# Two-layer graph message passing with relation weights and an edge MLP

A Trainium2 kernel in raw Bass, and a series of changes to it. Each change is traced through the code, then its result is given.

The kernel checks on chip whether the edge lists fit its windowed scheme and branches on `fits`; otherwise a general scattered path runs. On the fast path GPSIMD gathers table rows for one group of 1024 edges at a time into the eight slots of `rows`. In layer 0 PE reads a slot in `sum_slots` and raises `slots_summed`; in layer 1 DVE reads it in `add_rows` and raises `pre_added`. Those two counts, together with the DMA counts `rows_in`, `batch_in` and `p_stored`, order each gather of the loops `turn_of_rows` and `turn_of_groups` against the readers of its slot. After each group of the loops `turn_of_rows` and `turn_of_groups` GPSIMD also clears the buffer `spacer` and counts that on `spaced`, which it waits on before the next group.

## The inputs

The reference program's inputs, by name, type and shape:

~~~text
x: float32 [12500, 64]
src: int32 [212500]
dst: int32 [212500]
edge_attr_8: float32 [212500, 8]
edge_type_16: int32 [212500]
L0_gnn_weight: float32 [16, 64, 64]
L1_gnn_W1: float32 [136, 64]
L1_gnn_b1: float32 [64]
L1_gnn_W2: float32 [64, 64]
L1_gnn_b2: float32 [64]
~~~

## The kernel

This version passes the check below. Parts that the changes do not touch are left out, as marked.

~~~python
import concourse.bass as bass
import concourse.mybir as mybir
from concourse.alu_op_type import AluOpType as ALU
from contextlib import ExitStack
def gnn_kernel(nc, x, src, dst, edge_attr, edge_type, rel_weight, w1, b1, w2, b2, out):
    fp32, i32 = mybir.dt.float32, mybir.dt.int32
    ACT = mybir.ActivationFunctionType
    X = mybir.AxisListType.X
    ENG = mybir.EngineType
    P = 128
    N, D = x.shape
    E, F = edge_attr.shape
    R = rel_weight.shape[0]
    T = 8
    GE = T * P
    G = -(-E // GE)
    LAST = E - GE
    DUP = GE * (G - 1) - LAST
    SKIP = DUP // P
    HG = G // 2
    U = 8
    V = 4
    B = 4
    NIT = G // U
# ... lines 25 to 28 left out
    NP = G // 2
    T2 = T // 2
    Q = 2 * T2
    CP, CI = 120, 4
    CN = CP * CI
    NC = NIT - 1
    LP, LI = 125, 4
    LN0 = NC * CN
    NCOL = NC * CI + LI
    AC = 4
    NA = NC // AC + 2
    KA = D + 1
    ACCN = N + P
    BP = 125
    NT = E // P
    AHEAD = U
    EG = 6
    NWL = 2 + 4 + T + 4
    GB = G + B
    PG = 2
    NK = NA + EG // PG
    FAR = float(1 << 20)
    DONE = 2
    EVEN = (HG - 1) // 16 * 16
    IDS = 16 * 4
    assert PG * T == AC * CI and U - EG == PG and EG < U and G % U == 0 and G % 2 == 0 and LN0 + LP * LI == N and 0 < DUP and NC % AC == 1 and U == 8
    ctx = ExitStack()
    with ctx:
        def sb(name, shape, dt):
            return ctx.enter_context(nc.sbuf_tensor(name, shape, dt))
        def sem(name):
            return ctx.enter_context(nc.semaphore(name))
        def dram(name, shape, dt):
            return nc.dram_tensor(name, shape, dt, kind="Internal").ap()
        h_table = dram("h_table", (N, D), fp32)
        p_table = dram("p_table", (N, D), fp32)
        q_table = dram("q_table", (N + P, D), fp32)
        SROWS = P * (-(-(N + P) // P))
        sums0 = dram("sums0", (SROWS, KA), fp32)
        sums1 = dram("sums1", (SROWS, KA), fp32)
        acc = sb("acc", [P, ACCN], fp32)
        xs = sb("xs", [P, NCOL, D], fp32)
        src_tab = sb("src_tab", [P, G, T], i32)
        key0 = sb("key0", [P, G + 1, T], fp32)
        key1 = sb("key1", [P, GB, T], fp32)
        key_w = sb("key_w", [P, GB], fp32)
        head_rel = sb("head_rel", [HG, 2, T], fp32)
        head_f = sb("head_f", [HG, 2, P], fp32)
        base_row = sb("base_row", [1, G], i32)
        heads_i = sb("heads_i", [Q, NP, 2], i32)
        heads_f = sb("heads_f", [Q, NP, 2], fp32)
        key_p = sb("key_p", [P, NP, 2], fp32)
        place = sb("place", [P, 2, 2 * W1], fp32)
        nodes_t = sb("nodes_t", [P, 2 * D], fp32)
        spread = sb("spread", [Q, P], fp32)
        spread_first = sb("spread_first", [Q, P], fp32)
        slot_row_i = sb("slot_row_i", [1, P], i32)
        slot_row = sb("slot_row", [1, P], fp32)
        idx = sb("idx", [P, U, T], i32)
        spacer = sb("spacer", [P, T * D], fp32)
        rows = sb("rows", [P, U, T, D], fp32)
        onehot = sb("onehot", [P, 2, T, C0], fp32)
        slots = sb("slots", [P, 2, R, P], fp32)
        relus = sb("relus", [P, 2, T, KA], fp32)
        q_blk = sb("q_blk", [P, 2, T * D], fp32)
        z_blk = sb("z_blk", [P, T * D], fp32)
        z_slot = sb("z_slot", [P, U, KA], fp32)
        blocks = sb("blocks", [P, T], fp32)
        one_row = sb("one_row", [1, P], fp32)
        b1_row = sb("b1_row", [1, 2, 2, D], fp32)
        attr = sb("attr", [P, U, T * F], fp32)
        attr_t = sb("attr_t", [2 * T * F, U // 2, P], fp32)
        q_win = sb("q_win", [P, V, D], fp32)
        stage = sb("stage", [P, LP * LI], fp32)
        xc = sb("xc", [P, LI, D], fp32)
        sq = sb("sq", [P, LI, D], fp32)
        h = sb("h", [P, LI, D], fp32)
        h_t = sb("h_t", [P, LI // 2, LP], fp32)
        pq_out = sb("pq_out", [P, 2, LI, D], fp32)
        stat = sb("stat", [P, 4, LI], fp32)
        stat_a = sb("stat_a", [P, NK, 4, AC * CI], fp32)
        first_src = sb("first_src", [EG * T, P], i32)
        first_f = sb("first_f", [EG * T, P], fp32)
        ident = sb("ident", [P, P], fp32)
        iota_i = sb("iota_i", [P, C0], i32)
        iota_f = sb("iota_f", [P, C0], fp32)
        zero = sb("zero", [P, 1], fp32)
        ones = sb("ones", [P, 1], fp32)
        eps = sb("eps", [P, 1], fp32)
        zrows = sb("zrows", [P, D], fp32)
        w_types = sb("w_types", [P, R, 2 * D], fp32)
        w_attr = sb("w_attr", [2 * T * F, T, D], fp32)
        again = sb("again", [P, DUP], fp32)
        limit_i = sb("limit_i", [HG, 2], i32)
        limit = sb("limit", [HG, 2], fp32)
        w1ab = sb("w1ab", [P, 2, 2 * D], fp32)
        w2b = sb("w2b", [KA, D], fp32)
        extremes = sb("extremes", [P, 6], fp32)
        flag = sb("flag", [1, 1], i32)
        def edge_list(n, dt):
            v = acc[0:HG, n * 2 * GE:(n + 1) * 2 * GE]
            return (v.bitcast(i32) if dt == i32 else v).rearrange("g (a e) -> g a e", a=2)
        dst_i, src_i, typ_i = edge_list(0, i32), edge_list(1, i32), edge_list(2, i32)
        off0 = edge_list(3, i32)
        src_f, key0_g, key1_g = edge_list(1, fp32), edge_list(4, fp32), edge_list(2, fp32)
        flat_oh = onehot[:].rearrange("p a b c -> p (a b c)")
        of_group = flat_oh.rearrange("p (k u c) -> p k u c", k=4, u=U)
        oh1, oh1_t, placer, placer_t = (of_group[:, k] for k in range(4))
        relu_rows = relus[:].rearrange("p b t k -> p b (t k)")[:, :, 0:T * D]
        PW = AC * CI
        ring = lambda v, n: v[:, n * PW * D:(n + 1) * PW * D].rearrange("p (i d) -> p i d", d=D)
        xc_a = [ring(flat_oh, n) for n in range(4)] + [rows[:, EG:U].rearrange("p u t d -> p (u t) d")]
        XR = len(xc_a)
# ... lines 142 to 160 left out
        ps = ctx.enter_context(nc.psum_tensor("ps", [P, 8, 512], fp32))
# ... lines 162 to 167 left out
        pre_ps = ps_all[:, 0:2 * 512].rearrange("p (b c) -> p b c", b=2)
        z_ps = ps[:, 2, :]
        turn_ps = ps[:, 3, :]
        q_ps = ps[:, 4, 0:D]
        zw_ps = ps[0:KA, 5, 0:W1N]
        attrt_ps = ps[:, 6, 0:P]
        class Nodes:
            def __init__(self, p, n, at, pq_at):
                self.p, self.n = p, n
                bank, pq_bank = ps[:, at, :], ps[:, pq_at, :]
                self.x = bank[0:p, 0:n * D].rearrange("p (i d) -> p i d", d=D)
                self.ht = bank[:, n * D:n * D + n // 2 * P].rearrange("k (i p) -> k i p", p=P)[:, :, 0:p]
                self.pq = pq_bank[0:p, 0:2 * n * D].rearrange("p (i m) -> p i m", m=2 * D)
                self.out = self.x
                self.stage = stage[:, 0:p * n].rearrange("k (p i) -> k i p", i=n)
        chunk_nodes, last_nodes = Nodes(CP, CI, 7, 7), Nodes(LP, LI, 0, 1)
        ids_in = [sem(f"ids_in_{k}") for k in range(3)]
        x_in = [sem(f"x_in_{k}") for k in range(NA)]
        weights_in = sem("weights_in")
        base_in = sem("base_in")
        consts_made = sem("consts_made")
        pool_chain = sem("pool_chain")
        dve_chain = sem("dve_chain")
        heads_spread = sem("heads_spread")
        weights_copied = sem("weights_copied")
        src_float = sem("src_float")
        offsets_made = sem("offsets_made")
        keys_made = sem("keys_made")
        bad_made = sem("bad_made")
        bad_summed = sem("bad_summed")
        flag_made = sem("flag_made")
        prep_turned = sem("prep_turned")
        prep_copied = sem("prep_copied")
        centered_a = sem("centered_a")
        squared_a = sem("squared_a")
        var_made_a = sem("var_made_a")
        std_made_a = sem("std_made_a")
        rstd_made_a = sem("rstd_made_a")
        first_in = sem("first_in")
        first_float = sem("first_float")
        first_turned = sem("first_turned")
        first_idx = sem("first_idx")
        zero_made = sem("zero_made")
        acc_cleared = sem("acc_cleared")
        h_made_a = sem("h_made_a")
        h_stored = [sem(f"h_stored_{b}") for b in range(XR)]
        blocks_cleared = sem("blocks_cleared")
        batch_in = [sem(f"batch_in_{k}") for k in range(U // B)]
        rows_in = [sem(f"rows_in_{u}") for u in range(U)]
        spaced = sem("spaced")
        onehot0 = sem("onehot0")
        slots_summed = sem("slots_summed")
        slots_copied = sem("slots_copied")
        heads_in = sem("heads_in")
        heads_float = sem("heads_float")
        key_turned = sem("key_turned")
        key_copied = sem("key_copied")
        typed = sem("typed")
        nodes_copied = sem("nodes_copied")
        place_made = sem("place_made")
        placed = sem("placed")
        window_added = sem("window_added")
        layer0_summed = sem("layer0_summed")
        staged = sem("staged")
        turned = sem("turned")
        x_added = sem("x_added")
        x_added_sum = sem("x_added_sum")
        rstd_made = sem("rstd_made")
        centered = sem("centered")
        squared = sem("squared")
        var_made = sem("var_made")
        std_made = sem("std_made")
        h_made = sem("h_made")
        h_turned = sem("h_turned")
        ht_copied = sem("ht_copied")
        pq_made = sem("pq_made")
        pq_copied = sem("pq_copied")
        p_stored = sem("p_stored")
        q_stored = sem("q_stored")
        q_in = [sem(f"q_in_{u}") for u in range(V)]
        attr_in = [sem(f"attr_in_{h}") for h in range(U // B)]
        tail_in = sem("tail_in")
        onehot1 = sem("onehot1")
        placer1 = sem("placer1")
        onehots_turned = sem("onehots_turned")
        onehots_copied = sem("onehots_copied")
        q_picked = sem("q_picked")
        q_spread = sem("q_spread")
        z_masked = sem("z_masked")
        z_slotted = sem("z_slotted")
        z_placed = sem("z_placed")
        group_turned = sem("group_turned")
        turn_copied = sem("turn_copied")
        pre_made = sem("pre_made")
        pre_added = sem("pre_added")
        relu_made = sem("relu_made")
        z_made = sem("z_made")
        z_added = sem("z_added")
        layer1_summed = sem("layer1_summed")
# ... lines 267 to 276 left out
            def __init__(self, eng, s, wait=None):
                self.eng, self.s, self.at, self.n = eng, s, 0, 0
                self.wait = wait or (lambda eng, s, value: eng.wait_ge(s, value))
            def __call__(self, ins):
                self.n += 1
                ins.then_inc(self.s, 1)
                self.wait(self.eng, self.s, self.at + self.n)
            def enter(self, i, k):
                self.before = self.at + self.n
                self.at, self.n, self.k = self.before + i * k, 0, k
            def leave(self, turns):
                assert self.n == self.k, (self.n, self.k)
                self.at, self.n = self.before + turns * self.k, 0
        def group_rows(v):
            spans = ((0, HG * GE), (HG * GE, (HG + EVEN) * GE), ((HG + EVEN) * GE, (G - 1) * GE), (LAST, E))
            return [v[a:b].rearrange("(g e) -> g e", e=GE) for a, b in spans]
        def back(it, u, n):
            return (it if u >= n else it - 1), (u - n) % U
        def on(it, u, n):
            return (it if u + n < U else it + 1), (u + n) % U
        def wait_apart(eng, s, value):
            eng.wait_ge(s, value)
            eng.sem_inc(waited[eng.engine], 1)
        def node_rows(v, c):
            if isinstance(c, int) and c == NC:
                return v[LN0:N, :].rearrange("(p i) d -> p i d", i=LI)
            return v[0:LN0, :].rearrange("(c p i) d -> c p i d", p=CP, i=CI)[bass.ds(c, 1)].rearrange("c p i d -> p (c i) d")
# ... lines 304 to 316 left out
        def by_chunk(v, k):
            return v if k == NA - 1 else v.rearrange("p (c i) d -> p c i d", i=CI)
        def all_chunks(eng, chunk):
            with eng.Fori(0, NC) as c:
                chunk(c, chunk_nodes)
# ... lines 322 to 325 left out
            def tile(t, first):
                for v, to in ((src, s_src), (dst, s_dst), (edge_type, s_typ)):
                    sp.dma_start(to, v[bass.ds(first, P)].rearrange("(p a) -> p a", a=1)).then_inc(sc["ids", n], 16)
                sp.dma_start(s_attr[:, 0:F], edge_attr[bass.ds(first, P), :]).then_inc(sc["ids", n], 16)
# ... lines 330 to 375 left out
        def scattered_products(pe, n):
# ... lines 377 to 396 left out
            tile(NT)
            pe.sem_inc(sc["back_turned", n], 1)
            with pe.Fori(0, N // BP) as i:
                pe.wait_ge(sc["back_in", n], 16 * (i + 1))
                wait_apart(pe, sc["back_copied", n], i + 1)
                pe.transpose(ps[0:KA, 5, 0:BP], s_back[0:BP, :], ident[0:BP, 0:BP]).then_inc(sc["back_turned", n], 1)
        def scattered_sums(dve, n):
            chain = Chain(dve, sc["chain", n])
            chain(dve.memset(acc[:], 0.0))
            dve.sem_inc(sc["cleared", n], 1)
            dve.wait_ge(sc["consts", n], 6)
            chain(dve.tensor_copy(s_spare, s_spare_i))
            def tile(t, valid):
                dve.wait_ge(sc["ids", n], 64 * (t + 1))
                chain(dve.tensor_copy(s_dstf, s_dst))
                dve.sem_inc(sc["dst_float", n], 1)
                dve.wait_ge(sc["turned", n], t + 1)
                chain(dve.tensor_scalar(s_eq, ps[:, 0, 0:P], s_dstf, None, ALU.is_equal))
# ... lines 415 to 440 left out
            tile(NT, s_tail)
            dve.sem_inc(sc["back_copied", n], 1)
            with dve.Fori(0, N // BP) as i:
                dve.wait_ge(sc["back_turned", n], i + 2)
# ... lines 445 to 447 left out
        def _(sp):
            def load_edges(v, to, s):
                for part, rows_of in zip(group_rows(v), (to[:, 0, :], to[0:EVEN, 1, :], to[EVEN:HG - 1, 1, :], to[HG - 1:HG, 1, :])):
                    sp.dma_start(rows_of, part).then_inc(s, 16)
            def load_x(k):
                p, cols, rows_of = piece(k)
                sp.dma_start(by_chunk(xs[0:p, cols, :], k), rows_of(x)).then_inc(x_in[k], 16)
# ... lines 455 to 480 left out
            sp.dma_start(q_table[N:N + P, :], zrows[:]).then_inc(q_stored, 16)
            sp.sem_inc(p_stored, 16)
            def store_pq(c, nodes):
                wait_apart(sp, pq_copied, c + 2)
# ... lines 485 to 490 left out
            with sp.If(fits > 0):
                def batch(it, k):
                    g = it * U + k * B
                    wait_apart(sp, slots_summed, 2 * (g + B))
                    sp.dma_start(idx[:, k * B:(k + 1) * B, :], src_tab[:, bass.ds(g, B), :]).then_inc(batch_in[k], 16)
                sp.wait_ge(prep_copied, 4)
# ... lines 497 to 502 left out
                for k in range(U // B):
                    sp.wait_ge(slots_summed, 2 * (AHEAD + G - U + (k + 1) * B))
                    sp.dma_start(idx[:, k * B:(k + 1) * B, :], src_tab[:, k * B:(k + 1) * B, :]).then_inc(batch_in[k], 16)
                store_pq(NC - 1, chunk_nodes)
# ... lines 507 to 512 left out
            def store_out(c, nodes):
                wait_apart(sp, out_added, c + 2)
                cols = slice(NC * CI, NCOL) if nodes is last_nodes else bass.ds(c * CI, CI)
                sp.dma_start(node_rows(out, c), xs[0:nodes.p, cols, :]).then_inc(out_stored, 16)
            sp.wait_ge(base_in, IDS)
            sp.wait_ge(q_stored, 16 * (NC + 2))
            with sp.If(fits > 0):
                def attr_of(edges):
                    return edge_attr[edges, :].rearrange("(g t p) f -> p (g t) f", p=P, t=T)
                def attr_rows(a, b):
                    return attr[:, a:b, :].rearrange("p u (t f) -> p (u t) f", t=T)
                def load_attr(g, k):
                    sp.dma_start(attr_rows(k * B, (k + 1) * B), attr_of(bass.ds(g * GE, B * GE))).then_inc(attr_in[k], 16)
# ... lines 526 to 530 left out
                def load_idx(g, k):
                    sp.dma_start(idx[:, k * B:(k + 1) * B, :], src_tab[:, bass.ds(g, B), :]).then_inc(batch_in[k], 16)
# ... lines 533 to 538 left out
                def pairs(it, ahead=2):
                    for u in range(1, U, 2):
                        g = it * U + u
                        if ahead or u < V:
                            wait_apart(sp, pre_added, AHEAD + g + 1)
                            load_q(g + V - 1, (u + V - 1) % V)
                        if u % B == B - 1 and (ahead or u < B):
# ... lines 546 to 568 left out
            sp.wait_ge(out_stored, 16 * (NC + 1))
        @block.gpsimd
        def _(pool):
            for v in (ident[:], again[:], spread[:], spread_first[:]):
                pool.memset(v, 0.0).then_inc(pool_chain, 1)
            pool.memset(blocks[:], 1.0).then_inc(pool_chain, 1)
            pool.wait_ge(pool_chain, 5)
            pool.affine_select(out=blocks[:], in_=blocks[:], compare_op=ALU.is_ge, fill=0.0, base=0,
                               pattern=[[-W0, T]], channel_multiplier=1).then_inc(pool_chain, 1)
            pool.affine_select(out=ident[:], in_=ident[:], compare_op=ALU.not_equal, fill=1.0, base=0,
                               pattern=[[-1, P]], channel_multiplier=1).then_inc(consts_made, 1)
            pool.iota(iota_i[:], pattern=[[1, C0]], base=0, channel_multiplier=0).then_inc(consts_made, 1)
            pool.wait_ge(pool_chain, 6)
            pool.affine_select(out=blocks[:], in_=blocks[:], compare_op=ALU.is_ge, fill=0.0, base=W0 - 1,
                               pattern=[[W0, T]], channel_multiplier=-1).then_inc(consts_made, 1)
            pool.memset(one_row[:], 1.0).then_inc(consts_made, 1)
            pool.memset(zrows[:], 0.0).then_inc(consts_made, 1)
            pool.affine_select(out=again[:], in_=again[:], compare_op=ALU.not_equal, fill=FAR, base=-(HG - 1),
                               pattern=[[0, DUP]], channel_multiplier=1).then_inc(consts_made, 1)
            pool.iota(limit_i[:], pattern=[[HG, 2]], base=-DONE, channel_multiplier=1).then_inc(consts_made, 1)
            by_head = lambda v: v.rearrange("q (h w) -> q h w", w=W0)
            pool.affine_select(out=by_head(spread[:]), in_=by_head(spread[:]), compare_op=ALU.not_equal, fill=1.0, base=0,
                               pattern=[[-1, Q], [0, W0]], channel_multiplier=1).then_inc(consts_made, 1)
            by_first = lambda v: v.rearrange("q (h w) -> q h w", h=2)
            pool.affine_select(out=by_first(spread_first[:]), in_=by_first(spread_first[:]), compare_op=ALU.not_equal, fill=-1.0, base=0,
                               pattern=[[-T2, 2], [0, P // 2]], channel_multiplier=1).then_inc(consts_made, 1)
            pool.iota(by_first(slot_row_i[:]), pattern=[[P, 2], [1, P // 2]], base=0, channel_multiplier=0).then_inc(consts_made, 1)
            pool.wait_ge(consts_made, 10)
            def gather(table, u, t, s, of=None):
                at = idx[:, u, t:t + 1] if of is None else src_tab[:, of, t:t + 1]
                pool.indirect_dma_start(rows[:, u, t, :], None, table,
                                        bass.IndirectOffsetOnAxis(ap=at, axis=0)).then_inc(s, 16)
            pool.wait_ge(first_idx, 1)
            for u in range(EG):
                for t in range(T):
                    gather(x, u, t, rows_in[u])
            pool.wait_ge(flag_made, 1)
            fits = pool.value_load(flag[0:1, 0:1], min_val=0, max_val=1)
            for b in range(XR):
                pool.wait_ge(h_stored[b], 16 * len(range(b, NA, XR)))
            with pool.If(fits > 0):
                pool.wait_ge(prep_copied, 4)
                for u in range(EG, U):
                    for t in range(T):
                        gather(h_table, u, t, rows_in[u], of=u)
                for u in range(U):
                    pool.wait_ge(slots_summed, 2 * (AHEAD + u + 1))
                    for t in range(T):
                        gather(h_table, u, t, rows_in[u], of=U + u)
                pool.sem_inc(spaced, 1)
                def turn_of_rows(it, last=False):
                    for u in range(U):
                        wait_apart(pool, spaced, (it - 2) * U + u + 1)
                        if u % B == 0:
                            wait_apart(pool, batch_in[u // B], 16 * (it - 1))
                        wait_apart(pool, slots_summed, 2 * AHEAD + 2 * (it * U + u - 2))
                        for t in range(SKIP if last and u == U - 1 else 0, T):
                            gather(h_table, u, t, rows_in[u])
                        pool.memset(spacer[:], 0.0).then_inc(spaced, 1)
                with pool.Fori(2, NIT - 1) as it:
                    turn_of_rows(it)
                turn_of_rows(NIT - 1, last=True)
            with pool.Else():
                pool.wait_ge(h_made_a, NK)
                scattered_gathers(pool, 0)
            with pool.If(fits > 0):
                def turn_of_groups(it, last=False):
                    for u in range(U):
                        wait_apart(pool, spaced, (NIT - 2 + it) * U + u + 1)
                        if u == 0:
                            wait_apart(pool, p_stored, 16 * (NC + 2))
                        if u % B == 0:
                            wait_apart(pool, batch_in[u // B], 16 * (it + NIT - 1))
                        wait_apart(pool, pre_added, it * U + u + AHEAD - 2)
                        for j in range(SKIP if last and u == U - 1 else 0, T):
                            gather(p_table, u, j, rows_in[u])
                        pool.memset(spacer[:], 0.0).then_inc(spaced, 1)
                with pool.Fori(0, NIT - 1) as it:
                    turn_of_groups(it)
                turn_of_groups(NIT - 1, last=True)
            with pool.Else():
                pool.wait_ge(p_stored, 16 * (NC + 2))
                pool.wait_ge(q_stored, 16 * (NC + 2))
                scattered_gathers(pool, 1)
        @block.scalar
        def _(act):
            act.sem_inc(relu_made, AHEAD)
            act.sem_inc(pq_copied, 1)
            act.wait_ge(blocks_cleared, 2)
            loads = [(w_types[h * D:(h + 1) * D, :, h * D:(h + 1) * D], rel_weight.rearrange("r k m -> k r m")) for h in range(2)]
            loads += [(w1ab[half * D:(half + 1) * D, half, a * D:(a + 1) * D], w1[a * D:(a + 1) * D, :])
                      for half in range(2) for a in range(2)]
            loads += [(w_attr[j * F:(j + 1) * F, j, :], w1[2 * D:2 * D + F, :]) for j in range(T)]
            loads += [(b1_row[:, i, 1, :], b1.rearrange("(a m) -> a m", a=1)) for i in range(2)]
            loads += [(w2b[0:D, :], w2), (w2b[D:KA, :], b2.rearrange("(a m) -> a m", a=1))]
            assert len(loads) == NWL
            def load_weights(k):
                for to, v in loads[k * NWL // (NA - 1):(k + 1) * NWL // (NA - 1)]:
                    act.dma_start(to, v).then_inc(weights_in, 16)
            def copy_table(n):
                table, a, half = (src_tab, key0, key1)[n // 4], n // 2 % 2, n % 2
                act.wait_ge(prep_turned, n + 1)
                act.copy(table[:, a * HG:(a + 1) * HG, half * 4:half * 4 + 4].rearrange("p g t -> p t g"),
                         ps[:, n % 4, 0:4 * HG].rearrange("p (t g) -> p t g", g=HG)).then_inc(prep_copied, 1)
            def norm(k, first, end):
                if k < end:
                    p, n, _, xcv, sqv = normed(k)
                    act.wait_ge(centered_a, k + 1)
                    if k > NA:
                        act.wait_ge(var_made_a, k)
                    act.activation(sqv, xcv, ACT.Square).then_inc(squared_a, 1)
                if k > first:
                    p, n = normed(k - 1)[0:2]
                    act.wait_ge(var_made_a, k)
                    act.activation(stat_a[0:p, k - 1, 2, 0:n], stat_a[0:p, k - 1, 1, 0:n], ACT.Sqrt, bias=eps[0:p, :], scale=1.0 / D).then_inc(std_made_a, 1)
            for k in range(NA + 1):
                norm(k, 0, NA)
                if 1 <= k < NA:
                    load_weights(k - 1)
                if k == NA - 1:
                    act.wait_ge(ids_in[1], IDS)
                    act.copy(src_f, src_i).then_inc(src_float, 1)
            for n in range(4):
                copy_table(n)
            def clear(n):
                act.copy(acc[:, n * 2 * GE:(n + 1) * 2 * GE], zero[:].broadcast_to([P, 2 * GE])).then_inc(acc_cleared, 1)
# ... lines 695 to 707 left out
            def stage_sums(c, nodes):
                act.wait_ge(turned, c + 1)
                act.copy(stage[0:D, 0:nodes.p * nodes.n],
                         acc[0:D, (slice(LN0, N) if nodes is last_nodes else bass.ds(c * CN, CN))]).then_inc(staged, 1)
            def square_rows(c, nodes):
                p, n = nodes.p, nodes.n
                act.wait_ge(centered, c + 1)
                act.activation(sq[0:p, 0:n], xc[0:p, 0:n], ACT.Square).then_inc(squared, 1)
            def take_root(c, nodes):
                p, n = nodes.p, nodes.n
                act.wait_ge(var_made, c + 1)
                act.activation(stat[0:p, 2, 0:n], stat[0:p, 1, 0:n], ACT.Sqrt, bias=eps[0:p, :], scale=1.0 / D).then_inc(std_made, 1)
            def copy_ht(c, nodes):
                p, n = nodes.p, nodes.n
                act.wait_ge(h_turned, c + 2)
                act.wait_ge(pq_made, c + 1)
                act.copy(h_t[:, 0:n // 2, 0:p], nodes.ht).then_inc(ht_copied, 1)
# ... lines 725 to 735 left out
            def chunk_pq(c, nodes):
                for part in (stage_sums, square_rows, take_root, copy_ht, copy_pq):
                    part(c, nodes)
            act.wait_ge(flag_made, 1)
            fits = act.value_load(flag[0:1, 0:1], min_val=0, max_val=1)
            with act.If(fits > 0):
                def group(it, u):
                    g = it * U + u
                    m = it * (U // 2) + u // 2
                    if u % 2 == 0:
                        act.wait_ge(typed, AHEAD + m - 1)
                    for half in range(2):
                        act.wait_ge(slots_summed, 2 * AHEAD + 2 * g + half + 1)
                        t = slice(half * T2 // 2, (half + 1) * T2 // 2)
                        to = slots[:, u // 2 % 2].rearrange("p r (b t w) -> p b t r w", b=2, t=T2)[:, u % 2, t]
                        act.copy(to, slot_ps[:, u % 2, t, :].rearrange("p t (r w) -> p t r w", w=W0)).then_inc(slots_copied, 1)
                def copy_nodes(m):
                    act.wait_ge(typed, AHEAD + m + 1)
                    act.copy(nodes_t[:], nodes_ps).then_inc(nodes_copied, 1)
                act.wait_ge(key_turned, 1)
# ... lines 756 to 760 left out
                def turn_of_groups(it, last=False):
                    for u in range(U):
                        group(it, u)
                        if u % 2 == 0:
                            copy_nodes(it * (U // 2) + u // 2 - 1)
                        if u == 4:
                            act.wait_ge(window_added, AHEAD + it * U + DONE)
                            stage_sums(it - 1, chunk_nodes)
                        if u == 5:
                            square_rows(it - 1, chunk_nodes)
                        if u == 6:
                            take_root(it - 1, chunk_nodes)
                        if u == 7 and not last:
                            copy_ht(it - 1, chunk_nodes)
                            copy_pq(it - 1, chunk_nodes)
# ... lines 776 to 791 left out
            def chunk_out(c, nodes):
                act.wait_ge(out_made, c + 1)
                act.copy(stage[0:KA, 0:nodes.p * nodes.n],
                         acc[0:KA, (slice(LN0, N) if nodes is last_nodes else bass.ds(c * CN, CN))]).then_inc(out_staged, 1)
            with act.If(fits > 0):
                def copy_attr(it, u):
                    act.wait_ge(group_turned, AHEAD + it * (U // 2) + u // 2 + 1)
                    act.copy(attr_t[:, u // 2, :], attrt_ps).then_inc(turn_copied, 1)
                def copy_onehots(to, n, k):
                    act.wait_ge(onehots_turned, n)
                    act.copy(to[:, k * B:(k + 1) * B, :].rearrange("p u c -> p (u c)"), turn_ps).then_inc(onehots_copied, 1)
                def copy_relu(it, u):
                    act.wait_ge(pre_added, AHEAD + it * U + u + 1)
                    act.activation(relu_rows[:, u % 2, :], presum[:, u % 2, 0:T * D], ACT.Relu).then_inc(relu_made, 1)
                def step(it, u, first=False):
# ... lines 807 to 819 left out
                with act.Fori(1, NIT) as it:
                    for u in range(U):
                        step(it, u)
                        if u == 5:
                            act.wait_ge(z_added, AHEAD + it * U + DONE)
                            chunk_out(it - 1, chunk_nodes)
                copy_relu(NIT - 1, U - 1)
# ... lines 827 to 833 left out
        def _(dve):
# ... lines 835 to 841 left out
            chain(dve.memset(w_attr[:], 0.0))
            dve.sem_inc(blocks_cleared, 1)
            dve.memset(key0[:, G, :], FAR)
            dve.memset(key1[:, G:GB, :], FAR)
            dve.memset(key_w[:, G:GB], FAR)
            dve.memset(relus[:, :, :, D:KA], 1.0)
            dve.sem_inc(out_added, 1)
            dve.wait_ge(first_in, 16)
            dve.tensor_copy(first_f[:], first_src[:]).then_inc(first_float, 1)
# ... lines 851 to 853 left out
            def check_edges():
# ... lines 855 to 871 left out
                for col, op, bound in ((1, ALU.is_lt, 0.0), (2, ALU.is_gt, float(W1N - W0)), (3, ALU.is_lt, 0.0), (4, ALU.is_lt, 0.0)):
                    chain(dve.scalar_tensor_tensor(out=bad, in0=e[:, col:col + 1], scalar=bound, in1=bad, op0=op, op1=ALU.add))
                dve.sem_inc(bad_made, 1)
            def norm(k, first, end):
                if k < end:
# ... lines 877 to 912 left out
            def again_far(key):
                v = key[lo:HG, 1, 0:DUP]
                dve.tensor_tensor(v, v, again[lo:HG, :], ALU.add).then_inc(keys_made, 1)
# ... lines 916 to 927 left out
            def make_onehot0(g, b):
                dve.wait_ge(slots_summed, 2 * AHEAD + 2 * g - 2)
                dve.tensor_tensor(onehot[:, b], key0[:, bass.ds(g, 1), :].rearrange("p a (t c) -> p (a t) c", c=1).broadcast_to([P, T, C0]),
                                  iota_ps.rearrange("p (a c) -> p a c", a=1).broadcast_to([P, T, C0]), ALU.is_equal).then_inc(onehot0, 1)
# ... lines 932 to 949 left out
            def sum_squares(c, nodes):
                p, n = nodes.p, nodes.n
                dve.wait_ge(squared, c + 1)
                dve.tensor_reduce(stat[0:p, 1, 0:n], sq[0:p, 0:n], X, ALU.add).then_inc(var_made, 1)
# ... lines 954 to 961 left out
            def chunk_pq(c, nodes):
                for part in (add_sums, sum_squares, make_h):
                    part(c, nodes)
# ... lines 965 to 967 left out
            with dve.If(fits > 0):
                dve.sem_inc(window_added, AHEAD)
                dve.memset(acc[:, 2 * 2 * GE:3 * 2 * GE], 0.0)
                dve.memset(acc[:, 4 * 2 * GE:5 * 2 * GE], 0.0)
# ... lines 972 to 974 left out
                def add_windows(m):
# ... lines 976 to 979 left out
                    for b in range(2):
                        window = acc[0:D, bass.ds(bases[b], W1)]
                        if b == 1:
                            dve.wait_ge(window_added, AHEAD + 2 * m + 1)
                        dve.tensor_tensor(window, window, win_ps[:, b * W1:(b + 1) * W1], ALU.add).then_inc(window_added, 1)
                def make_place(m):
                    dve.tensor_tensor(place[:], key_p[:, bass.ds(m, 1), :].rearrange("p a (h c) -> p (a h) c", c=1).broadcast_to([P, 2, 2 * W1]),
                                      iota_ps.rearrange("p (a c) -> p a c", a=1).broadcast_to([P, 2, 2 * W1]), ALU.is_equal).then_inc(place_made, 1)
# ... lines 988 to 1004 left out
                add_windows(NP - 1)
                dve.wait_ge(window_added, AHEAD + G)
                dve.sem_inc(layer0_summed, 1)
            with dve.Else():
                dve.wait_ge(acc_cleared, 4)
                scattered_sums(dve, 0)
                dve.sem_inc(layer0_summed, 1)
                all_chunks(dve, chunk_pq)
            chunk_pq(NC, last_nodes)
            def chunk_out(c, nodes):
                xv = xs[0:nodes.p, (slice(NC * CI, NCOL) if nodes is last_nodes else bass.ds(c * CI, CI)), :]
                dve.wait_ge(out_made, c + 2)
                dve.tensor_tensor(xv, xv, nodes.out, ALU.add).then_inc(out_added, 1)
            dve.wait_ge(staged, NC + 1)
            with dve.If(fits > 0):
                dve.sem_inc(pre_added, AHEAD)
                def make_onehots(m, k):
                    dve.tensor_tensor(oh1[:, k * B:(k + 1) * B, :].rearrange("p u (t w) -> p (u t) w", w=W0),
                                      key1[:, bass.ds(m * B, B), :].rearrange("p u (t w) -> p (u t) w", w=1).broadcast_to([P, B * T, W0]),
                                      iota_f[:, 0:W0].rearrange("p (a w) -> p a w", a=1).broadcast_to([P, B * T, W0]), ALU.is_equal).then_inc(onehot1, 1)
                def make_placers(m, k):
                    dve.tensor_tensor(placer[:, k * B:(k + 1) * B, :],
                                      key_w[:, bass.ds(m * B, B)].rearrange("p (u c) -> p u c", c=1).broadcast_to([P, B, P]),
                                      iota_f[:, 0:P].rearrange("p (a c) -> p a c", a=1).broadcast_to([P, B, P]), ALU.is_equal).then_inc(placer1, 1)
                def count_edges(n, k):
                    dve.wait_ge(onehots_copied, n)
                    dve.tensor_reduce(z_slot[:, k * B:(k + 1) * B, D], oh1_t[:, k * B:(k + 1) * B, :], X, ALU.add)
                def add_rows(it, u):
                    dve.wait_ge(pre_made, AHEAD + it * U + u + 1)
                    skipped = (isinstance(it, int) and it == NIT - 1) + 1 if u == U - 1 else 0
                    dve.wait_ge(rows_in[u], 16 * T * (NIT + it + 1) - 16 * SKIP * skipped)
                    dve.tensor_tensor(presum[:, u % 2, 0:T * D], pre_ps[:, u % 2, :], rows[:, u].rearrange("p t d -> p (t d)"), ALU.add).then_inc(pre_added, 1)
                by_tile = lambda v: v.rearrange("p (t d) -> p t d", d=D)
                own_tile = blocks[:].rearrange("p (t a) -> p t a", a=1).broadcast_to([P, T, D])
                def mask_z(it, u):
                    dve.wait_ge(z_made, AHEAD + it * U + u + 1)
                    dve.tensor_tensor(by_tile(z_blk[:]), by_tile(z_ps), own_tile, ALU.mult).then_inc(z_masked, 1)
                def reduce_z(it, u):
                    dve.wait_ge(z_masked, it * U + u + 1)
                    dve.tensor_reduce(z_slot[:, u, 0:D], z_blk[:].rearrange("p (t d) -> p d t", d=D), X, ALU.add).then_inc(z_slotted, 1)
# ... lines 1045 to 1052 left out
                def spread_q(it, u):
                    dve.wait_ge(q_picked, it * U + u + 1)
                    dve.tensor_tensor(by_tile(q_blk[:, u % 2, :]), q_ps.rearrange("p (a d) -> p a d", a=1).broadcast_to([P, T, D]),
                                      own_tile, ALU.mult).then_inc(q_spread, 1)
# ... lines 1057 to 1079 left out
                make_placers(0, 0)
                dve.memset(acc[:], 0.0).then_inc(z_added, AHEAD)
                for u in range(U):
                    step(0, u, first=True)
# ... lines 1084 to 1094 left out
                add_window(NIT - 1, U - 1)
                dve.wait_ge(z_added, AHEAD + G)
                dve.sem_inc(layer1_summed, 1)
            with dve.Else():
                scattered_sums(dve, 1)
                dve.sem_inc(layer1_summed, 1)
                all_chunks(dve, chunk_out)
            chunk_out(NC, last_nodes)
        @block.tensor
        def _(pe):
            for s, n in ((slots_summed, 2 * AHEAD), (typed, AHEAD), (pre_made, AHEAD), (z_made, AHEAD), (group_turned, AHEAD),
                         (turned, 1), (h_turned, 1), (pq_made, 1), (out_made, 1)):
                pe.sem_inc(s, n)
            pe.wait_ge(consts_made, 1)
            pe.wait_ge(first_float, 1)
# ... lines 1110 to 1157 left out
            def chunk_pq(c, nodes):
                turn_sums(c, nodes)
                turn_h(c, nodes)
                multiply_h(c, nodes)
# ... lines 1162 to 1165 left out
            with pe.If(fits > 0):
# ... lines 1167 to 1170 left out
                def sum_slots(g, it, u, first):
# ... lines 1172 to 1176 left out
                    pe.wait_ge(onehot0, g + 1)
                    pe.wait_ge(rows_in[u], 16 * T * (it + 1) - (16 * SKIP if isinstance(g, int) and g == G - 1 else 0))
                    for t in range(T):
                        last = pe.matmul(slot_ps[t % 2 * D:(t % 2 + 1) * D, b, t // 2, :], rows[:, u, t, :], onehot[:, b, t, :], start=True, stop=True)
                        if t % 4 == 3:
                            last.then_inc(slots_summed, 1)
                def apply_types(m, b):
                    pe.wait_ge(slots_copied, 4 * (m + 1))
                    for r in range(R):
                        last = pe.matmul(nodes_ps, slots[:, b, r, :], w_types[:, r, :], start=(r == 0), stop=(r == R - 1))
                    last.then_inc(typed, 1)
# ... lines 1188 to 1204 left out
                def turn_of_groups(it, last=False):
                    for u in range(U):
                        step(it, u)
                        if u == 4:
                            turn_sums(it - 1, chunk_nodes)
                        if u == 7 and not last:
                            turn_h(it - 1, chunk_nodes)
                            multiply_h(it - 1, chunk_nodes)
# ... lines 1213 to 1232 left out
            with pe.If(fits > 0):
# ... lines 1234 to 1239 left out
                def turn_onehots(v, k):
                    for b in range(B):
                        last = pe.transpose(turn_ps[:, b * P:(b + 1) * P], v[:, k * B + b, :], ident[:])
                    last.then_inc(onehots_turned, 1)
# ... lines 1244 to 1253 left out
                def sum_group(it, u):
                    pe.wait_ge(relu_made, AHEAD + it * U + u + 1)
                    pe.matmul(z_ps, oh1[:, u, :], relu_rows[:, u % 2, :], start=True, stop=True).then_inc(z_made, 1)
                def place_z(it, u):
                    pe.wait_ge(z_slotted, it * U + u + 1)
                    pe.matmul(zw_ps, z_slot[:, u, :], placer[:, u, :], start=True, stop=True).then_inc(z_placed, 1)
# ... lines 1260 to 1302 left out
_INS = ['x', 'src', 'dst', 'edge_attr_8', 'edge_type_16', 'L0_gnn_weight', 'L1_gnn_W1', 'L1_gnn_b1', 'L1_gnn_W2', 'L1_gnn_b2']
def kernel(**inputs):
# ... lines 1305 to 1310 left out
    for name in _INS:
        a = _np.ascontiguousarray(inputs[name])
        arrays[f"in_{name}_dram"] = a
        args.append(nc.dram_tensor(f"in_{name}_dram", a.shape, _mybir.dt.from_np(a.dtype), kind="ExternalInput").ap())
    shape = inputs["x"].shape
    args.append(nc.dram_tensor("out_0_dram", shape, _mybir.dt.float32, kind="ExternalOutput").ap())
# ... lines 1317 to 1320 left out
~~~

## The check

Each version is built for the chip and then run in the instruction-level simulator with its race detector on. The run must end, and the outputs must be finite and agree with the reference within bounds. A version can fail by a data race (a PSUM bank conflict among them), a semaphore race, a deadlock, NaN or inf, wrong values, a read of memory that it has not written, or a refusal by the build. The simulator fills memory that was never written with NaN and refuses most reads of bytes that still belong to an earlier tile.

## Change 1, to the kernel above

~~~diff
--- before.py
+++ after.py
@@ -639,10 +639,10 @@
                             wait_apart(pool, p_stored, 16 * (NC + 2))
                         if u % B == 0:
                             wait_apart(pool, batch_in[u // B], 16 * (it + NIT - 1))
-                        wait_apart(pool, pre_added, it * U + u + AHEAD - 2)
+                        wait_apart(pool, pre_added, it * U + u + AHEAD - 1)
                         for j in range(SKIP if last and u == U - 1 else 0, T):
                             gather(p_table, u, j, rows_in[u])
-                        pool.memset(spacer[:], 0.0).then_inc(spaced, 1)
+                            pool.memset(spacer[:, j:j + 1], 0.0).then_inc(spaced, 1)
                 with pool.Fori(0, NIT - 1) as it:
                     turn_of_groups(it)
                 turn_of_groups(NIT - 1, last=True)
~~~

In the GPSIMD `turn_of_groups`, the change raises the `pre_added` threshold by one and replaces the whole-`spacer` memset per group with a one-column memset after each gather, each incrementing `spaced`. Two things are to be checked: whether the new `pre_added` threshold keeps gathers off `rows[:, u]` until its last reader finishes, and whether the `spaced` waits order each `spacer` write after earlier writes of the same bytes.

DVE opens layer 1 with `dve.sem_inc(pre_added, AHEAD)`, a seed of 8, and `add_rows` adds one after it reads `rows[:, u]`. At group g = it * U + u the threshold g + 7 shows groups 0 to g - 2 added, while the slot's previous layer-1 reader is group g - 8. In turn 0 the `p_stored` wait comes before the gathers and needs the finished layer-0 result. The reuse of `rows` is covered.

`spaced` stands at S = (NIT - 2) * U + 1 when every memset of `turn_of_rows` is done, and S is the threshold at it = 0, u = 0. That group now issues eight memsets, columns 0 to 7, worth eight increments. The threshold at u = 1 is only S + 1, so the memset of column 0 alone opens it; `pre_added` asks for 8 there, which is the seed. The group at u = 1 then rewrites column 1 with no wait that shows the first write of column 1 complete.

Both writes store 0.0, so a chip would keep the same bytes; the check still counts two unordered writes as a race.

Verdict: it fails with a data race.

Result: the version failed with a data race.

~~~text
RaceCondition: Single-core race (core 0)
WRITE(spacer) without proper synchronization with prior op WRITE(spacer) which is Pool instruction #1878, but this WRITE is only synchronized with Pool instructions through #1876.
Prior Instruction I-1779 :  PL Memset out=[dt.float32@spacer_set+1:[[512, 128], [1, 1]]] mode=Const constant=0  update:S[spaced]++1
Current Instruction I-1819 :  PL Memset out=[dt.float32@spacer_set+1:[[512, 128], [1, 1]]] mode=Const constant=0  update:S[spaced]++1
~~~

## Change 2, to the kernel above

~~~diff
--- before.py
+++ after.py
@@ -615,16 +615,13 @@
                     pool.wait_ge(slots_summed, 2 * (AHEAD + u + 1))
                     for t in range(T):
                         gather(h_table, u, t, rows_in[u], of=U + u)
-                pool.sem_inc(spaced, 1)
                 def turn_of_rows(it, last=False):
                     for u in range(U):
-                        wait_apart(pool, spaced, (it - 2) * U + u + 1)
                         if u % B == 0:
                             wait_apart(pool, batch_in[u // B], 16 * (it - 1))
-                        wait_apart(pool, slots_summed, 2 * AHEAD + 2 * (it * U + u - 2))
+                        wait_apart(pool, slots_summed, 2 * AHEAD + 2 * (it * U + u - 1))
                         for t in range(SKIP if last and u == U - 1 else 0, T):
                             gather(h_table, u, t, rows_in[u])
-                        pool.memset(spacer[:], 0.0).then_inc(spaced, 1)
                 with pool.Fori(2, NIT - 1) as it:
                     turn_of_rows(it)
                 turn_of_rows(NIT - 1, last=True)
@@ -634,15 +631,13 @@
             with pool.If(fits > 0):
                 def turn_of_groups(it, last=False):
                     for u in range(U):
-                        wait_apart(pool, spaced, (NIT - 2 + it) * U + u + 1)
                         if u == 0:
                             wait_apart(pool, p_stored, 16 * (NC + 2))
                         if u % B == 0:
                             wait_apart(pool, batch_in[u // B], 16 * (it + NIT - 1))
-                        wait_apart(pool, pre_added, it * U + u + AHEAD - 2)
+                        wait_apart(pool, pre_added, it * U + u + AHEAD - 1)
                         for j in range(SKIP if last and u == U - 1 else 0, T):
                             gather(p_table, u, j, rows_in[u])
-                        pool.memset(spacer[:], 0.0).then_inc(spaced, 1)
                 with pool.Fori(0, NIT - 1) as it:
                     turn_of_groups(it)
                 turn_of_groups(NIT - 1, last=True)
~~~

The change removes the `spacer` memsets and every use of `spaced` from the GPSIMD gather loops, and raises their `slots_summed` and `pre_added` thresholds by one group. Two things are to be checked: whether the remaining waits order every gather into `rows[:, u]` after the last read of that slot, and whether each raised threshold can be reached without the gather that waits on it.

Each layer-0 group gives `slots_summed` two increments, at t = 3 and t = 7, over a seed of 16; the Trainium skill's page "TensorE: Matmul & The Clock Gate" says MATMULs complete in program order. At g = it * U + u the threshold 16 + 2 * (g - 1) shows groups 0 to g - 2 summed, and `rows[:, u]` was last read by group g - 8. In layer 1, `pre_added` at g + 7 over a seed of 8 shows `add_rows` done through g - 2. In turn 0, `p_stored` at 16 * (NC + 2) needs the last chunk, which DVE starts after `dve.wait_ge(window_added, AHEAD + G)`, when all layer-0 windows are in.

Both thresholds ask for group g - 2, whose gathers Pool issued two groups before this wait. Its `sum_slots` waits for its own `rows_in[u]` and `onehot0`, and `make_onehot0` for the sums through g - 4. Its `add_rows` waits for its own `rows_in[u]` and `pre_made`. The gather of g is needed by neither, and the removed memsets leave nothing for `spaced` to order.

Verdict: it passes the check.

Result: the version passed the check.

## Change 3, on top of change 2

~~~diff
--- before.py
+++ after.py
@@ -85,7 +85,7 @@
         slot_row_i = sb("slot_row_i", [1, P], i32)
         slot_row = sb("slot_row", [1, P], fp32)
         idx = sb("idx", [P, U, T], i32)
-        spacer = sb("spacer", [P, T * D], fp32)
+        spacer = sb("spacer", [1, T], fp32)
         rows = sb("rows", [P, U, T, D], fp32)
         onehot = sb("onehot", [P, 2, T, C0], fp32)
         slots = sb("slots", [P, 2, R, P], fp32)
@@ -615,13 +615,16 @@
                     pool.wait_ge(slots_summed, 2 * (AHEAD + u + 1))
                     for t in range(T):
                         gather(h_table, u, t, rows_in[u], of=U + u)
+                pool.sem_inc(spaced, T)
                 def turn_of_rows(it, last=False):
                     for u in range(U):
+                        wait_apart(pool, spaced, T * ((it - 2) * U + u + 1))
                         if u % B == 0:
                             wait_apart(pool, batch_in[u // B], 16 * (it - 1))
                         wait_apart(pool, slots_summed, 2 * AHEAD + 2 * (it * U + u - 1))
                         for t in range(SKIP if last and u == U - 1 else 0, T):
                             gather(h_table, u, t, rows_in[u])
+                            pool.memset(spacer[:, t:t + 1], 0.0).then_inc(spaced, 1)
                 with pool.Fori(2, NIT - 1) as it:
                     turn_of_rows(it)
                 turn_of_rows(NIT - 1, last=True)
@@ -631,6 +634,7 @@
             with pool.If(fits > 0):
                 def turn_of_groups(it, last=False):
                     for u in range(U):
+                        wait_apart(pool, spaced, T * ((NIT - 2 + it) * U + u + 1) - SKIP)
                         if u == 0:
                             wait_apart(pool, p_stored, 16 * (NC + 2))
                         if u % B == 0:
@@ -638,6 +642,7 @@
                         wait_apart(pool, pre_added, it * U + u + AHEAD - 1)
                         for j in range(SKIP if last and u == U - 1 else 0, T):
                             gather(p_table, u, j, rows_in[u])
+                            pool.memset(spacer[:, j:j + 1], 0.0).then_inc(spaced, 1)
                 with pool.Fori(0, NIT - 1) as it:
                     turn_of_groups(it)
                 turn_of_groups(NIT - 1, last=True)
~~~

The change makes `spacer` one partition by `T` columns, memsets one column after each gather with an increment of `spaced`, and restores the `spaced` waits with thresholds counted per gather. Two things are to be checked: whether every `spaced` threshold, with its `SKIP` term, equals the increments issued before it, and whether each column of `spacer` is rewritten only after its previous write is known complete.

`pool.sem_inc(spaced, T)` starts the count at 8, and each memset adds one. Before (it, u) in `turn_of_rows`, (it - 2) * U + u groups of eight have been issued, a total of 8 * ((it - 2) * U + u + 1), which is the threshold. The last group there starts at t = SKIP and issues 8 - SKIP memsets, leaving 8 * ((NIT - 2) * U + 1) - SKIP. `turn_of_groups` adds eight per group, so before (it, u) the total is 8 * ((NIT - 2 + it) * U + u + 1) - SKIP, again the threshold. Its own short group comes after its last wait. Every threshold equals the count issued before it.

Within a group, memset t writes column t alone, so the eight writes share no bytes. A column's previous write lies one group back, or two back for columns below SKIP at the first layer-1 group. The wait at the head of each group asks for the whole issued count, so it passes only when every earlier memset has completed. Each rewrite is ordered.

Verdict: it passes the check.

Result: the version passed the check.

## Change 4, to the kernel above

~~~diff
--- before.py
+++ after.py
@@ -634,7 +634,6 @@
             with pool.If(fits > 0):
                 def turn_of_groups(it, last=False):
                     for u in range(U):
-                        wait_apart(pool, spaced, (NIT - 2 + it) * U + u + 1)
                         if u == 0:
                             wait_apart(pool, p_stored, 16 * (NC + 2))
                         if u % B == 0:
~~~

The change removes the wait on `spaced` from the GPSIMD `turn_of_groups`, leaving its memset of `spacer` and the increment of `spaced` in place. Two things are to be checked: whether the `pre_added` and `p_stored` waits alone protect `rows[:, u]` from an early gather, and whether each memset of `spacer` is still ordered after the one before it, including the last from `turn_of_rows`.

`add_rows` raises `pre_added` by one after it reads `rows[:, u]`, over a seed of 8. At g = it * U + u the wait for g + 6 shows groups 0 to g - 3 added, and the slot's previous layer-1 reader is g - 8. In turn 0, `p_stored` at 16 * (NC + 2) needs the last chunk, which DVE starts after `dve.wait_ge(window_added, AHEAD + G)`. `rows` is protected without `spaced`.

Every memset writes all of `spacer`. The last `spaced` wait in `turn_of_rows`, at it = NIT - 1 and u = 7, asks for (NIT - 3) * U + 8: the seed of 1 and every memset through u = 6. The memset of u = 7 is issued after it, behind its group's gathers, and raises only `spaced`. The first layer-1 group waits on `p_stored`, `batch_in[0]` and `pre_added`, which are raised by DMAs, SP and DVE. Its memset then overwrites the same bytes with no wait that shows the u = 7 write complete.

Both writes store 0.0, so a chip would keep the same bytes; the detector still sees an unordered pair.

Verdict: it fails with a data race.

Result: the version failed with a data race.

~~~text
RaceCondition: Single-core race (core 0)
WRITE(spacer) without proper synchronization with prior op WRITE(spacer) which is Pool instruction #1874, but this WRITE is only synchronized with Pool instructions through #1868.
Prior Instruction I-1701 :  PL Memset out=[dt.float32@spacer_set:[[512, 128], [1, 512]]] mode=Const constant=0  update:S[spaced]++1
Current Instruction I-1788 :  PL Memset out=[dt.float32@spacer_set:[[512, 128], [1, 512]]] mode=Const constant=0  update:S[spaced]++1
~~~

## Change 5, to the kernel above

~~~diff
--- before.py
+++ after.py
@@ -634,7 +634,7 @@
             with pool.If(fits > 0):
                 def turn_of_groups(it, last=False):
                     for u in range(U):
-                        wait_apart(pool, spaced, (NIT - 2 + it) * U + u + 1)
+                        wait_apart(pool, spaced, T * ((NIT - 2 + it) * U + u + 1) - SKIP)
                         if u == 0:
                             wait_apart(pool, p_stored, 16 * (NC + 2))
                         if u % B == 0:
~~~

The change rewrites the `spaced` threshold in the GPSIMD `turn_of_groups` as `T` times the former value minus `SKIP`, leaving the memsets and their increments as they were. Two things are to be checked: whether the increments of `spaced` issued before each wait reach its threshold, and whether that threshold orders each memset of `spacer` after the preceding one.

`spaced` gets 1 from `pool.sem_inc(spaced, 1)` and one per group over the (NIT - 2) * U groups of `turn_of_rows`. Pool meets the first wait of `turn_of_groups` with n = (NIT - 2) * U + 1 increments issued, and the threshold there is 8 * n - SKIP. G rounds E / GE up, so DUP is below 1024 and SKIP is at most 7. Five edge lists of 2048 columns lie inside `acc`, so N is at least 10112, NC at least 21 and n at least 161; with n = 161 the wait asks for at least 1281.

The missing increments come from the memset behind this same wait on Pool's stream. The gathers of it = 0, u = 0 are behind it too, so `rows_in[0]` never reaches the 16 * T * (NIT + 1) of `add_rows`. `pre_added` stays at its seed of 8, and `copy_relu`, which needs 9, stops on ACT.

At the second place, so high a count would include every earlier memset, so no order of `spacer` is lost. The wait simply never passes, and the engines deadlock.

Verdict: it deadlocks.

Result: the version deadlocked.

~~~text
DeadlockException: Deadlock detected!
simulate(): machine quiescent with 21 timeline(s) still parked — deadlock:
  core 0 I-1761: parked on SemWait { wait: SyncWait { sync_type: semaphore, id: 154, ant_name: Some("spaced"), wait_mode: sem_ge_reg, wait_value: None, wait_reg: Some("Pool_tmp_1758") }, receive_overhead_ns: 8 }
  core 0 I-2803: parked on SemWait { wait: SyncWait { sync_type: semaphore, id: 203, ant_name: Some("pre_added"), wait_mode: sem_ge_imm, wait_value: Some(9), wait_reg: None }, receive_overhead_ns: 8 }
  core 0 I-2805: parked on DeviceAcquire { device: Engine { engine: Activation, component: WAIT_STAGE }, role: OTHER, parts: DeviceParts { mask: 65535, mode: 0 } }
  core 0 I-2807: parked on DeviceAcquire { device: Engine { engine: Activation, component: WAIT_STAGE }, role: OTHER, parts: DeviceParts { mask: 65535, mode: 0 } }
[cut]
~~~
